# A change to a kernel

A Trainium2 kernel in Tile for eight cores. Each change is traced through the code before it is run; then its result is given, and at the end why.

## The inputs

From the reference program:

~~~python
kernel_name = 'mk_adj_resnorm_d2_adj_256_c4acf1'
~~~

The reference program's inputs, by name, type and shape, before any split over the cores:

~~~text
x: bfloat16 [128, 128, 256]
adj: bfloat16 [128, 128, 128]
L0_gnn_w_se: bfloat16 [3, 256]
L0_gnn_b_se: bfloat16 [3]
L0_gnn_conv1_w: bfloat16 [256, 256, 1]
L0_gnn_bn1_g: bfloat16 [256]
L0_gnn_bn1_b: bfloat16 [256]
L0_gnn_bn1_m: bfloat16 [256]
L0_gnn_bn1_v: bfloat16 [256]
L0_gnn_conv2_w: bfloat16 [256, 256, 17]
L0_gnn_bn2_g: bfloat16 [256]
L0_gnn_bn2_b: bfloat16 [256]
L0_gnn_bn2_m: bfloat16 [256]
L0_gnn_bn2_v: bfloat16 [256]
L0_gnn_w_msg: bfloat16 [256, 256]
L0_gnn_b_msg: bfloat16 [256]
L0_gnn_w_ih: bfloat16 [768, 512]
L0_gnn_b_ih: bfloat16 [768]
L0_gnn_w_hh: bfloat16 [768, 256]
L0_gnn_b_hh: bfloat16 [768]
L1_gnn_weight: bfloat16 [256, 256]
L1_gnn_bias: bfloat16 [256]
~~~

## The kernel

This version passes the check below.

~~~python
import concourse.bass as bass
import concourse.tile as tile
from concourse import mybir
BF = mybir.dt.bfloat16
F32 = mybir.dt.float32
AF = mybir.ActivationFunctionType
OP = mybir.AluOpType
EPS = 1e-5
LV = 2
Q = 1 << LV
MB = 128 // Q
PADM = 8 // Q
M = MB + 2 * PADM
NB = 16
GB = 4
NG = NB // GB
GROUPS = [(0, 4), (4, 4), (8, 4), (12, 2), (14, 2)]
TAPS = 17
def bitrev(v):
    r = 0
    for _ in range(LV):
        r = (r << 1) | (v & 1)
        v >>= 1
    return r
def input_shard_spec():
    a = ("core_a", "core_b", "hbm")
    return {"x": (a, None, None), "adj": (a, None, None)}
def fir_leaves(taps, phases, sub, depth):
    if depth == 0:
        return [(taps, phases[0])]
    a, b = taps[0::2], taps[1::2]
    s = [t | (b[i] if i < len(b) else frozenset()) for i, t in enumerate(a)]
    e, o = phases[0::2], phases[1::2]
    ze = e[1:] + [(e[0][0], e[0][1] + 1)]
    d0 = lambda: [sub(u, v) for u, v in zip(e, o)]
    d2 = lambda: [sub(u, v) for u, v in zip(ze, o)]
    return (fir_leaves(a, d0(), sub, depth - 1) + fir_leaves(s, o, sub, depth - 1)
            + fir_leaves(b, d2(), sub, depth - 1))
def kernel(tc, ins, outs):
    nc = tc.nc
    V, G, A, T = nc.vector, nc.gpsimd, nc.scalar, nc.tensor
    ins = {k: v[tuple(slice(None) for _ in v.shape)] for k, v in ins.items()}
    out = outs[0][:, :, :]
    x, adj = ins["x"], ins["adj"]
    groups = [list(range(8))]
    from contextlib import ExitStack
    with ExitStack() as es:
        cp = es.enter_context(tc.tile_pool(name="const", bufs=1))
        wk = es.enter_context(tc.tile_pool(name="work", bufs=2))
        w1 = es.enter_context(tc.tile_pool(name="work1", bufs=1))
        big = es.enter_context(tc.tile_pool(name="big", bufs=1))
        pcv = es.enter_context(tc.tile_pool(name="pcv", bufs=1, space=bass.MemoryType.PSUM))
        pm = es.enter_context(tc.tile_pool(name="pm", bufs=5, space=bass.MemoryType.PSUM))
        def bank(name):
            return pm.tile([128, 512], F32, name=name, tag="mm")
        def bankb(name):
            return pm.tile([128, 1024], BF, name=name, tag="mm")
        xs = [cp.tile([128, GB, 256], BF, name=f"xs{g}") for g in range(NG)]
        adjn = cp.tile([128, NB, 128], BF, name="adjn")
        w1n = cp.tile([128, 2, 256], BF, name="w1n")
        wmn = cp.tile([128, 2, 256], BF, name="wmn")
        w2n = big.tile([128, 2, 256 * TAPS], BF, name="w2n", offset=0)
        wihn = cp.tile([128, 6, 512], BF, name="wihn")
        whhn = cp.tile([128, 6, 256], BF, name="whhn")
        wL = cp.tile([128, 2, 256], BF, name="wL")
        wsen = cp.tile([3, 256], BF, name="wsen")
        rows = cp.tile([32, 128], BF, name="rows")
        bmsg = cp.tile([128, 256], BF, name="bmsg")
        bL = cp.tile([128, 256], BF, name="bL")
        bse = cp.tile([128, 3], BF, name="bse")
        S, C = nc.sync, nc.scalar
        ident = cp.tile([128, 128], BF, name="ident")
        V.memset(ident[:], 1.0)
        G.affine_select(out=ident[:], in_=ident[:], compare_op=OP.is_equal, fill=0.0, base=0,
                        pattern=[[-1, 128]], channel_multiplier=1)
        G.dma_start(out=wsen[:], in_=ins["L0_gnn_w_se"])
        r = 0
        rowof = {}
        for nm in ("bn1_g", "bn1_b", "bn1_m", "bn1_v", "bn2_g", "bn2_b", "bn2_m", "bn2_v", "b_ih", "b_hh"):
            t = ins["L0_gnn_" + nm]
            n = t.shape[0] // 128
            rowof[nm] = r
            (G, C)[r // 2 % 2].dma_start(out=rows[r:r + n, :], in_=t.rearrange("(t p) -> t p", p=128))
            r += n
        nrow = r
        def ldx(g):
            S.dma_start(out=xs[g][:], in_=x[GB * g:GB * g + GB].rearrange("b n d -> n b d"))
        ldx(0)
        S.dma_start(out=w1n[:], in_=ins["L0_gnn_conv1_w"].rearrange("(t p) i k -> p t (i k)", p=128))
        ldx(1)
        ldx(2)
        ldx(3)
        w2src = ins["L0_gnn_conv2_w"].rearrange("(t p) i k -> p t (i k)", p=128)
        def ldw2(h):
            for t in range(2):
                sl = slice(h * 128 * TAPS, (h + 1) * 128 * TAPS)
                S.dma_start(out=w2n[:, t, sl], in_=w2src[:, t, sl])
        ldw2(0)
        S.dma_start(out=wmn[:], in_=ins["L0_gnn_w_msg"].rearrange("(t p) i -> p t i", p=128))
        ldw2(1)
        S.dma_start(out=bmsg[:], in_=ins["L0_gnn_b_msg"].unsqueeze(0).to_broadcast([128, 256]))
        S.dma_start(out=bse[:], in_=ins["L0_gnn_b_se"].unsqueeze(0).to_broadcast([128, 3]))
        S.dma_start(out=adjn[:], in_=adj.rearrange("b n m -> n b m"))
        S.dma_start(out=whhn[:], in_=ins["L0_gnn_w_hh"].rearrange("(t p) i -> p t i", p=128))
        S.dma_start(out=wihn[:], in_=ins["L0_gnn_w_ih"].rearrange("(t p) i -> p t i", p=128))
        S.dma_start(out=wL[:], in_=ins["L1_gnn_weight"].rearrange("(t p) o -> p t o", p=128))
        S.dma_start(out=bL[:], in_=ins["L1_gnn_bias"].unsqueeze(0).to_broadcast([128, 256]))
        perm = cp.tile([128, 128], BF, name="perm")
        V.tensor_copy(perm[:].rearrange("p (q m) -> p q m", m=MB)[:, 0], ident[:, 0::Q])
        for q in range(1, Q):
            V.tensor_copy(perm[:].rearrange("p (q m) -> p q m", m=MB)[:, q], ident[:, bitrev(q)::Q])
        invp = cp.tile([128, 128], BF, name="invp")
        pi_ = bankb("pinv")
        T.transpose(pi_[:, 0:128], perm[:], ident[:])
        V.tensor_copy(invp[:], pi_[:, 0:128])
        mhalf = cp.tile([128, 8], F32, name="mhalf")
        V.memset(mhalf[:], -0.5)
        hp = cp.tile([128, 2, Q, NB, M], BF, name="hp")
        for kt in range(2):
            v = hp[:, kt].rearrange("p q b m -> p (q b) m")
            V.memset(v[:, :, 0:PADM], 0.0)
            V.memset(v[:, :, PADM + MB:M], 0.0)
        pv = bankb("pv")
        T.transpose(pv[:, 0:nrow], rows[0:nrow, :], ident[0:nrow, 0:nrow])
        vec = cp.tile([128, nrow], F32, name="vec")
        V.tensor_copy(vec[:], pv[:, 0:nrow])
        def vc(nm, n=2, off=0):
            return vec[:, rowof[nm] + off:rowof[nm] + off + n]
        sc = {}
        for k in ("1", "2"):
            s_ = cp.tile([128, 2], F32, name="scale" + k)
            b_ = cp.tile([128, 2], F32, name="bias" + k)
            V.tensor_scalar(s_[:], vc(f"bn{k}_v"), EPS, None, OP.add)
            G.tensor_tensor(s_[:], s_[:], mhalf[:, 0:2], OP.pow)
            V.tensor_tensor(s_[:], s_[:], vc(f"bn{k}_g"), OP.mult)
            V.tensor_tensor(b_[:], s_[:], vc(f"bn{k}_m"), OP.mult)
            V.tensor_tensor(b_[:], vc(f"bn{k}_b"), b_[:], OP.subtract)
            sc[k] = (s_, b_)
        brz = cp.tile([128, 4], F32, name="brz")
        V.tensor_tensor(brz[:], vc("b_ih", 4), vc("b_hh", 4), OP.add)
        V.tensor_scalar(brz[:, 0:2], brz[:, 0:2], 0.5, None, OP.mult)
        V.tensor_scalar(brz[:, 2:4], brz[:, 2:4], -0.5, None, OP.mult)
        evac_ctr = [0]
        def evac(o, i):
            evac_ctr[0] += 1
            if evac_ctr[0] % 2:
                A.copy(o, i)
            else:
                V.tensor_copy(o, i)
        def wtrans(dst, nat, n_ot, n_kt):
            for kt in range(n_kt):
                for o0 in range(0, n_ot, 8):
                    n = min(8, n_ot - o0)
                    p = bankb("wt")
                    for j in range(n):
                        T.transpose(p[:, 128 * j:128 * j + 128], nat[:, o0 + j, 128 * kt:128 * kt + 128], ident[:])
                    evac(dst[:, kt, 128 * o0:128 * (o0 + n)], p[:, 0:128 * n])
        w1T = cp.tile([128, 2, 256], BF, name="w1T")
        wmT = cp.tile([128, 2, 256], BF, name="wmT")
        wseT = cp.tile([128, 2, 4], BF, name="wseT")
        wihT = cp.tile([128, 4, 768], BF, name="wihT")
        whhT = cp.tile([128, 2, 768], BF, name="whhT")
        wtrans(w1T, w1n, 2, 2)
        wtrans(wmT, wmn, 2, 2)
        pse = bankb("pse")
        for kt in range(2):
            T.transpose(pse[:, 4 * kt:4 * kt + 3], wsen[:, 128 * kt:128 * kt + 128], ident[0:3, 0:3])
        V.tensor_copy(wseT[:, :, 0:3], pse[:, 0:8].rearrange("p (k c) -> p k c", c=4)[:, :, 0:3])
        xT = cp.tile([128, 2, NB * 128], BF, name="xT")
        xT2 = cp.tile([128, 2, NB * 128], BF, name="xT2")
        adjT = cp.tile([128, NB, 128], BF, name="adjT")
        nmpT = cp.tile([128, 2, NB * 128], BF, name="nmpT")
        tabL = cp.tile([128, NB, 32], BF, name="tabL")
        tabR = cp.tile([128, NB, 32], BF, name="tabR")
        RBs = [cp.tile([128, 512], BF, name=f"RB{i}") for i in range(2)]
        for t_ in RBs:
            G.memset(t_[:], 0.0)
        V.memset(tabL[:], 0.0)
        V.memset(tabR[:], 0.0)
        V.memset(tabL[:, :, 14:16], -1.0)
        V.memset(tabR[:, :, 12:14], 1.0)
        def stage_x(g):
            p = bankb("px")
            for kt in range(2):
                for b in range(GB):
                    T.transpose(p[:, 512 * kt + 128 * b:512 * kt + 128 * b + 128],
                                xs[g][:, b, 128 * kt:128 * kt + 128], perm[:])
            sl = slice(512 * g, 512 * g + 512)
            V.tensor_copy(xT[:, :, sl], p[:].rearrange("p (k c) -> p k c", k=2))
            G.tensor_scalar(xT2[:, :, sl], xT[:, :, sl], 2.0, None, OP.mult)
            for ot in range(2):
                p = bank("pc1")
                for kt in range(2):
                    T.matmul(p[:], lhsT=w1T[:, kt, 128 * ot:128 * ot + 128], rhs=xT[:, kt, sl],
                             start=(kt == 0), stop=(kt == 1))
                A.activation(hp[:, ot, :, GB * g:GB * g + GB, PADM:PADM + MB].rearrange("p q b m -> p b q m"),
                             p[:].rearrange("p (b q m) -> p b q m", q=Q, b=GB), AF.Relu,
                             bias=sc["1"][1][:, ot:ot + 1], scale=sc["1"][0][:, ot:ot + 1])
        def stage_s():
            ps = bank("ps")
            for b in range(NB):
                for kt in range(2):
                    T.matmul(ps[:, 4 * b:4 * b + 3], lhsT=xT[:, kt, 128 * b:128 * b + 128], rhs=wseT[:, kt, 0:3],
                             start=(kt == 0), stop=(kt == 1))
            s = w1.tile([128, NB, 3], F32, name="s")
            s2 = w1.tile([128, NB, 3], F32, name="s2")
            sq = w1.tile([128, NB, 1], F32, name="sq")
            V.tensor_tensor(s[:], ps[:, 0:4 * NB].rearrange("p (b c) -> p b c", c=4)[:, :, 0:3],
                            bse[:].unsqueeze(1).to_broadcast([128, NB, 3]), OP.add)
            tl, tr = tabL[:], tabR[:]
            V.tensor_copy(tr[:, :, 0:3], s[:])
            V.tensor_tensor(tr[:, :, 6:9], s[:], tr[:, :, 0:3], OP.subtract)
            V.tensor_copy(tr[:, :, 3:6], tr[:, :, 0:3])
            V.tensor_copy(tr[:, :, 9:12], tr[:, :, 6:9])
            for c, o in ((0, 0), (3, 6), (6, 0), (9, 6)):
                V.tensor_scalar(tl[:, :, c:c + 3], tr[:, :, o:o + 3], 2.0, None, OP.mult)
            V.tensor_tensor(s2[:], s[:], s[:], OP.mult)
            V.tensor_tensor(sq[:], s2[:, :, 0:1], s2[:, :, 1:2], OP.add)
            V.tensor_tensor(sq[:], sq[:], s2[:, :, 2:3], OP.add)
            V.tensor_copy(tr[:, :, 14:15], sq[:])
            V.tensor_tensor(tr[:, :, 15:16], sq[:], tr[:, :, 14:15], OP.subtract)
            V.tensor_scalar(tl[:, :, 12:14], tr[:, :, 14:16], -1.0, None, OP.mult)
        def stage_msg(g):
            ap_ = wk.tile([128, GB, Q, MB], BF, name="ap_")
            for q in range(Q):
                G.tensor_copy(ap_[:, :, q], adjn[:, GB * g:GB * g + GB, bitrev(q)::Q])
            p = bankb("pa")
            for b in range(GB):
                T.transpose(p[:, 128 * b:128 * b + 128], ap_[:, b].rearrange("p q m -> p (q m)"), ident[:])
            A.copy(adjT[:, GB * g:GB * g + GB].rearrange("p b n -> p (b n)"), p[:, 0:512])
            tl, tr = tabL[:, GB * g:GB * g + GB], tabR[:, GB * g:GB * g + GB]
            pt = bankb("pt")
            T.transpose(pt[:, 0:128], tl.rearrange("p b c -> p (b c)"), ident[:])
            T.transpose(pt[:, 128:256], tr.rearrange("p b c -> p (b c)"), invp[:])
            LT = wk.tile([128, 128], BF, name="LT")
            V.tensor_copy(LT[:], pt[:, 0:128])
            RB = RBs[g % 2]
            for b in range(GB):
                A.copy(RB[32 * b:32 * b + 32, 128 * b:128 * b + 128], pt[32 * b:32 * b + 32, 128:256])
            pd = bank("pd")
            T.matmul(pd[:], lhsT=LT[:], rhs=RB[:], start=True, stop=True)
            ex = wk.tile([128, 512], BF, name="ex")
            A.activation(ex[:], pd[:], AF.Exp)
            at = wk.tile([128, GB, 128], BF, name="at")
            G.tensor_tensor(at[:].rearrange("p b n -> p (b n)"), ex[:],
                            adjT[:, GB * g:GB * g + GB].rearrange("p b n -> p (b n)"), OP.mult)
            msg = wk.tile([128, GB, 256], BF, name="msg")
            for h in range(GB // 2):
                p = bank("pm_")
                for b2 in range(2):
                    for kt in range(2):
                        T.matmul(p[:, 256 * b2:256 * b2 + 256], lhsT=xT[:, kt, 128 * (GB * g + 2 * h + b2):128 * (GB * g + 2 * h + b2 + 1)],
                                 rhs=wmT[:, kt], start=(kt == 0), stop=(kt == 1))
                V.tensor_tensor(msg[:, 2 * h:2 * h + 2], p[:].rearrange("p (b d) -> p b d", b=2),
                                bmsg[:].unsqueeze(1).to_broadcast([128, 2, 256]), OP.add)
            V.tensor_scalar(msg[:], msg[:], 0.0, None, OP.max)
            for dt in range(2):
                p = bank("pn")
                for b in range(GB):
                    T.matmul(p[:, 128 * b:128 * b + 128], lhsT=msg[:, b, 128 * dt:128 * dt + 128],
                             rhs=at[:, b].rearrange("p (m h j) -> p j h m", h=2, j=2), start=True, stop=True)
                A.copy(nmpT[:, dt, 512 * g:512 * g + 512], p[:])
        slots = {}
        def add_slot(s):
            slots[s] = len(slots)
        for k in range(TAPS):
            add_slot(frozenset([k]))
        for k in range(0, 16, 2):
            add_slot(frozenset([k, k + 1]))
        for k in range(0, 16, 4):
            add_slot(frozenset([k, k + 2]))
        for k in range(0, 16, 4):
            add_slot(frozenset([k + 1, k + 3]))
        for k in range(0, 16, 4):
            add_slot(frozenset([k, k + 1, k + 2, k + 3]))
        NS = len(slots)
        w2T = cp.tile([128, 2, NS, 256], BF, name="w2T")
        def stage_w2(kt):
            for k0 in range(0, TAPS, 4):
                n = min(4, TAPS - k0)
                p = bankb("w2")
                for k in range(n):
                    for ot in range(2):
                        nat = w2n[:, ot].rearrange("p (i k) -> p i k", k=TAPS)
                        T.transpose(p[:, 256 * k + 128 * ot:256 * k + 128 * ot + 128],
                                    nat[:, 128 * kt:128 * kt + 128, k0 + k], ident[:])
                evac(w2T[:, kt, k0:k0 + n].rearrange("p k o -> p (k o)"), p[:, 0:256 * n])
            W = w2T[:, kt]
            V.tensor_tensor(W[:, 17:25], W[:, 0:16:2], W[:, 1:16:2], OP.add)
            V.tensor_tensor(W[:, 25:29], W[:, 0:16:4], W[:, 2:16:4], OP.add)
            G.tensor_tensor(W[:, 29:33], W[:, 1:16:4], W[:, 3:16:4], OP.add)
            V.tensor_tensor(W[:, 33:37], W[:, 17:25:2], W[:, 18:25:2], OP.add)
        sig = []
        def stage_pre(b0, nb):
            cache = {}
            n = [0]
            def ap(view):
                t, sh = view
                return t, sh
            def sub(u, v):
                key = (u, v)
                if key in cache:
                    return cache[key]
                (ku, su), (kv, sv) = u, v
                lu, lv = lens[ku] - su, lens[kv] - sv
                ln = min(lu, lv)
                sig.append(wk.tile([128, 2, nb, M], BF, name=f"sig{n[0]}"))
                k = ("s", len(sig) - 1)
                lens[k] = ln
                n[0] += 1
                (G if n[0] % 3 == 0 else V).tensor_tensor(
                    src(k)[:, :, :, 0:ln], src(ku)[:, :, :, su:su + ln], src(kv)[:, :, :, sv:sv + ln], OP.subtract)
                cache[key] = (k, 0)
                return cache[key]
            lens = {("h", p): M for p in range(Q)}
            def src(k):
                if k[0] == "h":
                    return hp[:, :, bitrev(k[1]), b0:b0 + nb, :]
                return sig[k[1]][:]
            lv = fir_leaves([frozenset([k]) for k in range(TAPS)], [(("h", p), 0) for p in range(Q)], sub, LV)
            return [(taps, lambda kt, i, k=k, sh=sh: src(k)[:, kt, :, sh + i:sh + i + MB])
                    for taps, (k, sh) in lv]
        xcT = {}
        def stage_conv(g, ot, leaves):
            b0, nb = GROUPS[g]
            W_, LW = 128 * nb, nb * MB
            cs = slice(128 * b0, 128 * b0 + W_)
            if ot == 0:
                xcT[g] = wk.tile([128, 2, W_], BF, name="xc")
            xc = xcT[g]
            pc = pcv.tile([128, 3, 512], F32, name="pc")
            m1 = wk.tile([128, 3, LW], F32, name="m1")
            u = wk.tile([128, 3, 2, LW], BF, name="u")
            for j1 in (0, 2, 1):
                for j2 in (0, 2, 1):
                    taps, view = leaves[3 * j1 + j2]
                    o = pc[:, j1, LW * j2:LW * j2 + LW].rearrange("p (b m) -> p b m", m=MB)
                    mm = [(i, kt) for kt in range(2) for i in range(len(taps))]
                    for c, (i, kt) in enumerate(mm):
                        T.matmul(o, lhsT=w2T[:, kt, slots[taps[i]], 128 * ot:128 * ot + 128],
                                 rhs=view(kt, i), start=(c == 0), stop=(c == len(mm) - 1))
                A.copy(m1[:, j1], pc[:, j1, LW:2 * LW])
                pj = pc[:, j1, 0:4 * LW].rearrange("p (h c) -> p h c", c=2 * LW)[:, :, 0:LW]
                V.tensor_tensor(u[:, j1], pj, m1[:, j1].unsqueeze(1).to_broadcast([128, 2, LW]), OP.add)
            v = wk.tile([128, W_], BF, name="v")
            vv = v[:].rearrange("p (b q m) -> p q b m", q=Q, m=MB)
            uv = u[:].rearrange("p a h (b m) -> p (a h) b m", m=MB)
            V.tensor_tensor(vv, uv[:, 0:4], uv[:, 2:6], OP.add)
            v2 = wk.tile([128, W_], BF, name="v2")
            V.scalar_tensor_tensor(v2[:], v[:], sc["2"][0][:, ot:ot + 1], xT[:, ot, cs], OP.mult, OP.add)
            A.activation(xc[:, ot], v2[:], AF.Relu, bias=sc["2"][1][:, ot:ot + 1])
        yT_t = {}
        def stage_gate(g):
            b0, nb = GROUPS[g]
            W_ = 128 * nb
            cs = slice(128 * b0, 128 * b0 + W_)
            def mm(p, c0, parts):
                ks = []
                if "h" in parts:
                    ks += [(whhT[:, kt], xT[:, kt, cs]) for kt in range(2)]
                if "i" in parts:
                    ks += [(wihT[:, 2 + kt], nmpT[:, kt, cs]) for kt in range(2)]
                    ks += [(wihT[:, kt], xcT[g][:, kt]) for kt in range(2)]
                for c, (w, r_) in enumerate(ks):
                    T.matmul(p, lhsT=w[:, c0:c0 + 128], rhs=r_, start=(c == 0), stop=(c == len(ks) - 1))
            yT = wk.tile([128, 2, W_], BF, name="yT")
            yT_t[g] = yT
            rr = wk.tile([128, 2, W_], BF, name="rr")
            zz = wk.tile([128, 2, W_], BF, name="zz")
            nn = wk.tile([128, 2, W_], BF, name="nn")
            tt = w1.tile([128, 2, W_], F32, name="tt")
            for ot in range(2):
                p = bank("pr")[:, 0:W_]
                mm(p, 128 * ot, "hi")
                A.activation(rr[:, ot], p, AF.Tanh, bias=brz[:, ot:ot + 1], scale=0.5)
                V.tensor_scalar(rr[:, ot], rr[:, ot], 0.5, 0.5, OP.mult, OP.add)
            for ot in range(2):
                p = bank("ph")[:, 0:W_]
                mm(p, 512 + 128 * ot, "h")
                V.scalar_tensor_tensor(tt[:, ot], p, vc("b_hh", 1, 4 + ot), rr[:, ot], OP.add, OP.mult)
            for ot in range(2):
                p = bank("pi")[:, 0:W_]
                mm(p, 512 + 128 * ot, "i")
                V.tensor_tensor(tt[:, ot], p, tt[:, ot], OP.add)
                A.activation(nn[:, ot], tt[:, ot], AF.Tanh, bias=vc("b_ih", 1, 4 + ot))
            for ot in range(2):
                p = bank("pz")[:, 0:W_]
                mm(p, 256 + 128 * ot, "hi")
                A.activation(zz[:, ot], p, AF.Tanh, bias=brz[:, 2 + ot:3 + ot], scale=-0.5)
            V.tensor_scalar(zz[:], zz[:], 0.5, 0.5, OP.mult, OP.add)
            V.tensor_tensor(nn[:], nn[:], xT[:, :, cs], OP.subtract)
            V.tensor_tensor(nn[:], nn[:], zz[:], OP.mult)
            V.tensor_tensor(yT[:], xT2[:, :, cs], nn[:], OP.add)
        wLc = cp.tile([128, 2, 256], BF, name="wLc")
        def stage_wL():
            ones = cp.tile([128, 128], BF, name="ones")
            V.memset(ones[:], 1.0 / 256)
            p = bank("pw")
            for kt in range(2):
                T.matmul(p[:, 0:256], lhsT=ones[:], rhs=wL[:, kt], start=(kt == 0), stop=(kt == 1))
            for kt in range(2):
                V.scalar_tensor_tensor(wLc[:, kt], p[:, 0:256], -1.0, wL[:, kt], OP.mult, OP.add)
        def rstd_of(mv, nb, name):
            ve = wk.tile([128, nb], F32, name=name + "v")
            rs = wk.tile([128, nb], F32, name=name)
            nm = wk.tile([128, nb], F32, name=name + "n")
            V.tensor_scalar(ve[:], mv[:, :, 1], EPS, None, OP.add)
            G.tensor_tensor(rs[:], ve[:], mhalf[:, 0:nb], OP.pow)
            V.scalar_tensor_tensor(nm[:], mv[:, :, 0], -1.0, rs[:], OP.mult, OP.mult)
            return rs, nm
        def stage_out(g):
            b0, nb = GROUPS[g]
            last = g == len(GROUPS) - 1
            yT = yT_t[g]
            py = bankb("py")
            for b in range(nb):
                for kt in range(2):
                    T.transpose(py[:, 256 * b + 128 * kt:256 * b + 128 * kt + 128],
                                yT[:, kt, 128 * b:128 * b + 128], ident[:])
            st = wk.tile([128, nb, 6], F32, name="st")
            mv = wk.tile([128, nb, 2], F32, name="mv")
            for b in range(nb):
                V.bn_stats(st[:, b], py[:, 256 * b:256 * b + 256])
                V.bn_aggr(mv[:, b], st[:, b])
            rs, nm = rstd_of(mv, nb, "rs")
            x1 = wk.tile([128, nb, 256], BF, name="x1")
            su = wk.tile([128, nb, 256], BF, name="su")
            for h in range(nb // 2):
                p = bank("pp")
                for b2 in range(2):
                    b = 2 * h + b2
                    for kt in range(2):
                        T.matmul(p[:, 256 * b2:256 * b2 + 256], lhsT=yT[:, kt, 128 * b:128 * b + 128],
                                 rhs=wLc[:, kt], start=(kt == 0), stop=(kt == 1))
                for b2 in range(2):
                    b = 2 * h + b2
                    A.activation(su[:, b], p[:, 256 * b2:256 * b2 + 256], AF.Copy, scale=rs[:, b:b + 1])
                    A.activation(x1[:, b], py[:, 256 * b:256 * b + 256], AF.Identity, bias=nm[:, b:b + 1],
                                 scale=rs[:, b:b + 1])
                (V if last else G).tensor_tensor(x1[:, 2 * h:2 * h + 2], x1[:, 2 * h:2 * h + 2],
                                                 bL[:].unsqueeze(1).to_broadcast([128, 2, 256]), OP.add)
            st2 = wk.tile([128, nb, 6], F32, name="st2")
            mv2 = wk.tile([128, nb, 2], F32, name="mv2")
            oN = wk.tile([128, nb, 256], BF, name="oN")
            for h in range(nb // 2):
                p = bank("po")
                for b2 in range(2):
                    b = 2 * h + b2
                    T.matmul(p[:, 256 * b2:256 * b2 + 256], lhsT=adjT[:, b0 + b], rhs=su[:, b],
                             start=True, stop=False)
                    T.matmul(p[:, 256 * b2:256 * b2 + 256], lhsT=invp[:], rhs=x1[:, b],
                             start=False, stop=True)
                for b2 in range(2):
                    b = 2 * h + b2
                    V.bn_stats(st2[:, b], p[:, 256 * b2:256 * b2 + 256])
                    V.bn_aggr(mv2[:, b], st2[:, b])
                rs2, nm2 = rstd_of(mv2[:, 2 * h:2 * h + 2], 2, "rt")
                for b2 in range(2):
                    b = 2 * h + b2
                    A.activation(oN[:, b], p[:, 256 * b2:256 * b2 + 256], AF.Identity, bias=nm2[:, b2:b2 + 1],
                                 scale=rs2[:, b2:b2 + 1])
            ev = big.tile([128, 8, nb * 256], BF, name=f"ev{nb}", offset=0)
            with tc.collective(replica_groups=groups, shared_outs=[ev[:]], sems=1) as cc:
                (recv,) = cc.sems
                cc.remote_dma_broadcast_einops(ev[:], oN[:].rearrange("p b d -> p (b d)"), remote_sem=recv,
                                               repeat="R p f -> S p R f")
                cc.wait_inc(recv, 16, acquire=[ev[:]])
            dst = out.rearrange("(r b) n d -> r n b d", r=8)
            for r in range(8):
                S.dma_start(out=dst[r, :, b0:b0 + nb], in_=ev[:, r].rearrange("p (b d) -> p b d", b=nb))
        for g in range(NG):
            stage_x(g)
        stage_w2(0)
        stage_w2(1)
        n = len(GROUPS)
        lv = {0: stage_pre(*GROUPS[0])}
        stage_s()
        stage_conv(0, 0, lv[0])
        stage_msg(0)
        stage_conv(0, 1, lv[0])
        stage_msg(1)
        wtrans(whhT, whhn, 6, 2)
        wtrans(wihT, wihn, 6, 4)
        stage_wL()
        for g in range(n):
            if g + 1 < n:
                lv[g + 1] = stage_pre(*GROUPS[g + 1])
                stage_conv(g + 1, 0, lv[g + 1])
            stage_gate(g)
            if g + 1 < n:
                stage_conv(g + 1, 1, lv[g + 1])
            if g < 2:
                stage_msg(g + 2)
            stage_out(g)
~~~

## The check

Each version is built for the chip and then run in the instruction-level simulator with its race detector on. The run must end, and the outputs must be finite and agree with the reference within bounds. A version can fail by a data race, a semaphore race, a deadlock, NaN or inf, wrong values, a read of memory that it has not written, or a refusal by the build. The simulator fills memory that was never written with NaN and refuses most reads of bytes that still belong to an earlier tile. Tile gives a tile its slot at its first write; tiles of one tag take their slots in the order in which the code first writes them, while other ready work may be reordered; a deadlock over slots is found when the kernel is built.

## Change 1, to the kernel above

~~~diff
--- before.py
+++ after.py
@@ -49,7 +49,7 @@
         wk = es.enter_context(tc.tile_pool(name="work", bufs=2))
         w1 = es.enter_context(tc.tile_pool(name="work1", bufs=1))
         big = es.enter_context(tc.tile_pool(name="big", bufs=1))
-        pcv = es.enter_context(tc.tile_pool(name="pcv", bufs=1, space=bass.MemoryType.PSUM))
+        pcv = es.enter_context(tc.tile_pool(name="pcv", bufs=3, space=bass.MemoryType.PSUM))
         pm = es.enter_context(tc.tile_pool(name="pm", bufs=5, space=bass.MemoryType.PSUM))
         def bank(name):
             return pm.tile([128, 512], F32, name=name, tag="mm")
@@ -80,7 +80,7 @@
             t = ins["L0_gnn_" + nm]
             n = t.shape[0] // 128
             rowof[nm] = r
-            (G, C)[r // 2 % 2].dma_start(out=rows[r:r + n, :], in_=t.rearrange("(t p) -> t p", p=128))
+            C.dma_start(out=rows[r:r + n, :], in_=t.rearrange("(t p) -> t p", p=128))
             r += n
         nrow = r
         def ldx(g):
@@ -120,26 +120,25 @@
             v = hp[:, kt].rearrange("p q b m -> p (q b) m")
             V.memset(v[:, :, 0:PADM], 0.0)
             V.memset(v[:, :, PADM + MB:M], 0.0)
-        pv = bankb("pv")
-        T.transpose(pv[:, 0:nrow], rows[0:nrow, :], ident[0:nrow, 0:nrow])
         vec = cp.tile([128, nrow], F32, name="vec")
-        V.tensor_copy(vec[:], pv[:, 0:nrow])
+        sc = {k: (cp.tile([128, 2], F32, name="scale" + k), cp.tile([128, 2], F32, name="bias" + k)) for k in "12"}
+        brz = cp.tile([128, 4], F32, name="brz")
         def vc(nm, n=2, off=0):
             return vec[:, rowof[nm] + off:rowof[nm] + off + n]
-        sc = {}
-        for k in ("1", "2"):
-            s_ = cp.tile([128, 2], F32, name="scale" + k)
-            b_ = cp.tile([128, 2], F32, name="bias" + k)
-            V.tensor_scalar(s_[:], vc(f"bn{k}_v"), EPS, None, OP.add)
-            G.tensor_tensor(s_[:], s_[:], mhalf[:, 0:2], OP.pow)
-            V.tensor_tensor(s_[:], s_[:], vc(f"bn{k}_g"), OP.mult)
-            V.tensor_tensor(b_[:], s_[:], vc(f"bn{k}_m"), OP.mult)
-            V.tensor_tensor(b_[:], vc(f"bn{k}_b"), b_[:], OP.subtract)
-            sc[k] = (s_, b_)
-        brz = cp.tile([128, 4], F32, name="brz")
-        V.tensor_tensor(brz[:], vc("b_ih", 4), vc("b_hh", 4), OP.add)
-        V.tensor_scalar(brz[:, 0:2], brz[:, 0:2], 0.5, None, OP.mult)
-        V.tensor_scalar(brz[:, 2:4], brz[:, 2:4], -0.5, None, OP.mult)
+        def stage_vec():
+            pv = bankb("pv")
+            T.transpose(pv[:, 0:nrow], rows[0:nrow, :], ident[0:nrow, 0:nrow])
+            V.tensor_copy(vec[:], pv[:, 0:nrow])
+            for k in ("1", "2"):
+                s_, b_ = sc[k]
+                V.tensor_scalar(s_[:], vc(f"bn{k}_v"), EPS, None, OP.add)
+                G.tensor_tensor(s_[:], s_[:], mhalf[:, 0:2], OP.pow)
+                V.tensor_tensor(s_[:], s_[:], vc(f"bn{k}_g"), OP.mult)
+                V.tensor_tensor(b_[:], s_[:], vc(f"bn{k}_m"), OP.mult)
+                V.tensor_tensor(b_[:], vc(f"bn{k}_b"), b_[:], OP.subtract)
+            V.tensor_tensor(brz[:], vc("b_ih", 4), vc("b_hh", 4), OP.add)
+            V.tensor_scalar(brz[:, 0:2], brz[:, 0:2], 0.5, None, OP.mult)
+            V.tensor_scalar(brz[:, 2:4], brz[:, 2:4], -0.5, None, OP.mult)
         evac_ctr = [0]
         def evac(o, i):
             evac_ctr[0] += 1
@@ -160,12 +159,11 @@
         wseT = cp.tile([128, 2, 4], BF, name="wseT")
         wihT = cp.tile([128, 4, 768], BF, name="wihT")
         whhT = cp.tile([128, 2, 768], BF, name="whhT")
-        wtrans(w1T, w1n, 2, 2)
-        wtrans(wmT, wmn, 2, 2)
-        pse = bankb("pse")
-        for kt in range(2):
-            T.transpose(pse[:, 4 * kt:4 * kt + 3], wsen[:, 128 * kt:128 * kt + 128], ident[0:3, 0:3])
-        V.tensor_copy(wseT[:, :, 0:3], pse[:, 0:8].rearrange("p (k c) -> p k c", c=4)[:, :, 0:3])
+        def stage_wse():
+            pse = bankb("pse")
+            for kt in range(2):
+                T.transpose(pse[:, 4 * kt:4 * kt + 3], wsen[:, 128 * kt:128 * kt + 128], ident[0:3, 0:3])
+            V.tensor_copy(wseT[:, :, 0:3], pse[:, 0:8].rearrange("p (k c) -> p k c", c=4)[:, :, 0:3])
         xT = cp.tile([128, 2, NB * 128], BF, name="xT")
         xT2 = cp.tile([128, 2, NB * 128], BF, name="xT2")
         adjT = cp.tile([128, NB, 128], BF, name="adjT")
@@ -187,7 +185,9 @@
                                 xs[g][:, b, 128 * kt:128 * kt + 128], perm[:])
             sl = slice(512 * g, 512 * g + 512)
             V.tensor_copy(xT[:, :, sl], p[:].rearrange("p (k c) -> p k c", k=2))
-            G.tensor_scalar(xT2[:, :, sl], xT[:, :, sl], 2.0, None, OP.mult)
+            G.tensor_scalar(xT2[:, :, sl], xT[:, :, sl], 2.0, 0.0, OP.mult, OP.add)
+        def stage_c1(g):
+            sl = slice(512 * g, 512 * g + 512)
             for ot in range(2):
                 p = bank("pc1")
                 for kt in range(2):
@@ -196,6 +196,7 @@
                 A.activation(hp[:, ot, :, GB * g:GB * g + GB, PADM:PADM + MB].rearrange("p q b m -> p b q m"),
                              p[:].rearrange("p (b q m) -> p b q m", q=Q, b=GB), AF.Relu,
                              bias=sc["1"][1][:, ot:ot + 1], scale=sc["1"][0][:, ot:ot + 1])
+        msgs = {}
         def stage_s():
             ps = bank("ps")
             for b in range(NB):
@@ -254,6 +255,9 @@
                 V.tensor_tensor(msg[:, 2 * h:2 * h + 2], p[:].rearrange("p (b d) -> p b d", b=2),
                                 bmsg[:].unsqueeze(1).to_broadcast([128, 2, 256]), OP.add)
             V.tensor_scalar(msg[:], msg[:], 0.0, None, OP.max)
+            msgs[g] = (msg, at)
+        def stage_nmp(g):
+            msg, at = msgs[g]
             for dt in range(2):
                 p = bank("pn")
                 for b in range(GB):
@@ -328,19 +332,19 @@
             if ot == 0:
                 xcT[g] = wk.tile([128, 2, W_], BF, name="xc")
             xc = xcT[g]
-            pc = pcv.tile([128, 3, 512], F32, name="pc")
             m1 = wk.tile([128, 3, LW], F32, name="m1")
             u = wk.tile([128, 3, 2, LW], BF, name="u")
             for j1 in (0, 2, 1):
+                pc = pcv.tile([128, 512], F32, name="pc")
                 for j2 in (0, 2, 1):
                     taps, view = leaves[3 * j1 + j2]
-                    o = pc[:, j1, LW * j2:LW * j2 + LW].rearrange("p (b m) -> p b m", m=MB)
+                    o = pc[:, LW * j2:LW * j2 + LW].rearrange("p (b m) -> p b m", m=MB)
                     mm = [(i, kt) for kt in range(2) for i in range(len(taps))]
                     for c, (i, kt) in enumerate(mm):
                         T.matmul(o, lhsT=w2T[:, kt, slots[taps[i]], 128 * ot:128 * ot + 128],
                                  rhs=view(kt, i), start=(c == 0), stop=(c == len(mm) - 1))
-                A.copy(m1[:, j1], pc[:, j1, LW:2 * LW])
-                pj = pc[:, j1, 0:4 * LW].rearrange("p (h c) -> p h c", c=2 * LW)[:, :, 0:LW]
+                A.copy(m1[:, j1], pc[:, LW:2 * LW])
+                pj = pc[:, 0:4 * LW].rearrange("p (h c) -> p h c", c=2 * LW)[:, :, 0:LW]
                 V.tensor_tensor(u[:, j1], pj, m1[:, j1].unsqueeze(1).to_broadcast([128, 2, LW]), OP.add)
             v = wk.tile([128, W_], BF, name="v")
             vv = v[:].rearrange("p (b q m) -> p q b m", q=Q, m=MB)
@@ -350,6 +354,7 @@
             V.scalar_tensor_tensor(v2[:], v[:], sc["2"][0][:, ot:ot + 1], xT[:, ot, cs], OP.mult, OP.add)
             A.activation(xc[:, ot], v2[:], AF.Relu, bias=sc["2"][1][:, ot:ot + 1])
         yT_t = {}
+        gst = {}
         def stage_gate(g):
             b0, nb = GROUPS[g]
             W_ = 128 * nb
@@ -368,7 +373,7 @@
             rr = wk.tile([128, 2, W_], BF, name="rr")
             zz = wk.tile([128, 2, W_], BF, name="zz")
             nn = wk.tile([128, 2, W_], BF, name="nn")
-            tt = w1.tile([128, 2, W_], F32, name="tt")
+            tt = wk.tile([128, 2, W_], F32, name="tt")
             for ot in range(2):
                 p = bank("pr")[:, 0:W_]
                 mm(p, 128 * ot, "hi")
@@ -378,6 +383,9 @@
                 p = bank("ph")[:, 0:W_]
                 mm(p, 512 + 128 * ot, "h")
                 V.scalar_tensor_tensor(tt[:, ot], p, vc("b_hh", 1, 4 + ot), rr[:, ot], OP.add, OP.mult)
+            gst[g] = (mm, yT, rr, zz, nn, tt, cs, W_)
+        def stage_gate2(g):
+            mm, yT, rr, zz, nn, tt, cs, W_ = gst[g]
             for ot in range(2):
                 p = bank("pi")[:, 0:W_]
                 mm(p, 512 + 128 * ot, "i")
@@ -408,6 +416,7 @@
             G.tensor_tensor(rs[:], ve[:], mhalf[:, 0:nb], OP.pow)
             V.scalar_tensor_tensor(nm[:], mv[:, :, 0], -1.0, rs[:], OP.mult, OP.mult)
             return rs, nm
+        ost = {}
         def stage_out(g):
             b0, nb = GROUPS[g]
             last = g == len(GROUPS) - 1
@@ -439,6 +448,10 @@
                                  scale=rs[:, b:b + 1])
                 (V if last else G).tensor_tensor(x1[:, 2 * h:2 * h + 2], x1[:, 2 * h:2 * h + 2],
                                                  bL[:].unsqueeze(1).to_broadcast([128, 2, 256]), OP.add)
+            ost[g] = (x1, su)
+        def stage_outb(g):
+            b0, nb = GROUPS[g]
+            x1, su = ost[g]
             st2 = wk.tile([128, nb, 6], F32, name="st2")
             mv2 = wk.tile([128, nb, 2], F32, name="mv2")
             oN = wk.tile([128, nb, 256], BF, name="oN")
@@ -468,27 +481,49 @@
             dst = out.rearrange("(r b) n d -> r n b d", r=8)
             for r in range(8):
                 S.dma_start(out=dst[r, :, b0:b0 + nb], in_=ev[:, r].rearrange("p (b d) -> p b d", b=nb))
-        for g in range(NG):
-            stage_x(g)
-        stage_w2(0)
-        stage_w2(1)
         n = len(GROUPS)
-        lv = {0: stage_pre(*GROUPS[0])}
-        stage_s()
-        stage_conv(0, 0, lv[0])
-        stage_msg(0)
-        stage_conv(0, 1, lv[0])
-        stage_msg(1)
-        wtrans(whhT, whhn, 6, 2)
-        wtrans(wihT, wihn, 6, 4)
-        stage_wL()
-        for g in range(n):
-            if g + 1 < n:
-                lv[g + 1] = stage_pre(*GROUPS[g + 1])
-                stage_conv(g + 1, 0, lv[g + 1])
-            stage_gate(g)
-            if g + 1 < n:
-                stage_conv(g + 1, 1, lv[g + 1])
-            if g < 2:
-                stage_msg(g + 2)
-            stage_out(g)
+        lv = {}
+        with tc.manual_schedule(engines={mybir.EngineType.PE}):
+            stage_x(0)
+            wtrans(w1T, w1n, 2, 2)
+            stage_x(1)
+            stage_c1(0)
+            stage_vec()
+            stage_x(2)
+            stage_c1(1)
+            stage_x(3)
+            stage_c1(2)
+            stage_c1(3)
+            stage_wse()
+            stage_s()
+            stage_w2(0)
+            wtrans(wmT, wmn, 2, 2)
+            stage_w2(1)
+            lv[0] = stage_pre(*GROUPS[0])
+            stage_conv(0, 0, lv[0])
+            stage_msg(0)
+            wtrans(whhT, whhn, 6, 2)
+            stage_conv(0, 1, lv[0])
+            stage_nmp(0)
+            wtrans(wihT, wihn, 6, 4)
+            stage_wL()
+            nm = 1
+            for g in range(n):
+                if g + 1 < n:
+                    lv[g + 1] = stage_pre(*GROUPS[g + 1])
+                    stage_conv(g + 1, 0, lv[g + 1])
+                if g:
+                    stage_out(g - 1)
+                if nm < NG:
+                    stage_msg(nm)
+                stage_gate(g)
+                if g + 1 < n:
+                    stage_conv(g + 1, 1, lv[g + 1])
+                if g:
+                    stage_outb(g - 1)
+                if nm < NG:
+                    stage_nmp(nm)
+                    nm += 1
+                stage_gate2(g)
+            stage_out(n - 1)
+            stage_outb(n - 1)
~~~

### Trace

1. The diff, hunk by hunk.
- `pcv` goes from `bufs=1` to 3.
- The ten `rows` loads all go on `C`.
- `vec`, `sc` and `brz` are only allocated at the top. Their writes, with the `pv` bank, move into `stage_vec`.
- `wseT` is written in `stage_wse`. The `w1T` and `wmT` transposes move to the end.
- The `xT2` operation gains `0.0` and `OP.add`.
- `stage_c1` is split out of `stage_x`, and `stage_nmp` out of `stage_msg` through `msgs`.
- `pc` becomes `[128, 512]` F32, one per `j1`.
- `tt` moves from `w1` to `wk`.
- `stage_gate2` and `stage_outb` are split off through `gst` and `ost`.
- A new driver runs under `tc.manual_schedule` for PE.

2. PSUM space. The old `pc` was 3 * 512 * 4 = 6144 bytes, or three banks. The new one is one 2048-byte bank times three slots. With `pm` at five banks the sum is 8. For `nb=4`, LW = 128 and the outputs sit at columns 0, 128 and 256. `pj` slices `0:512` and takes columns 0:128 and 256:384, both written. `m1` takes 128:256, also written. Each bank holds one accumulation group at a time: `j2` 0, 2, 1 run to `stop` in turn. For `nb=2`, `0:4 * LW` is 0:256, inside the bank.

3. SBUF space, because `tt` is doubled.
- Const, padded to 32 bytes: loaded inputs through `bL` 26368, `bse`, identities and `mhalf` 832, `hp` 2*4*16*36*2 = 9216, `vec`, scales and `brz` 288. `w1T`, `wmT`, `wseT`, `wihT` and `whhT` are 11296. `xT`, `xT2`, `adjT` and `nmpT` are 28672. Tables and RB are 4096, `w2T` 37888, `wLc` and `ones` 1280. The sum is 119936.
- `big` is 17408 and `w1` is now 448.
- Per `wk` buffer: message tiles 5376, ten `sig` tiles 5760, `xc` 2048, `m1` and `u` 3072, `v` and `v2` 2048. Then `yT`, `rr`, `zz` and `nn` are 8192, `tt` 4096, `x1`, `su` and `oN` 6144, and statistics 448. That is 37184, doubled 74368.
- The total is 212160 against about 208 KiB. It fits by a few hundred bytes, narrowly, given that the Trainium skill (SBUF) puts usable space at about 208 KiB.

4. The `rows` loads. Each writes its own rows `r:r + n`, 28 in all, and the transpose in `stage_vec` reads `rows[0:nrow]` after them in code order. Moving from `G` to `C` leaves data and shapes unchanged. Tile emits the waits.

5. `xT2`: 2x + 0 is the same value, and the operands remain SBUF on `G`. `tensor_scalar` with two scalars is already used on `V` here. Nothing is altered numerically.

6. Who writes `sc["1"]` before its first read? The driver runs `stage_x(0)`, `wtrans(w1T, w1n, 2, 2)`, `stage_x(1)`, `stage_c1(0)`, and then `stage_vec()`. In `stage_c1(0)` with `ot=0`, the activation takes `bias=sc["1"][1][:, ot:ot + 1], scale=sc["1"][0][:, ot:ot + 1]`. The two tiles come from the new `sc = {k: (cp.tile(...), cp.tile(...)) ...}` line, which only allocates. The first write is `V.tensor_scalar(s_[:], vc(f"bn{k}_v"), EPS, None, OP.add)` inside `stage_vec`, one call later. The `memset` calls above cover `hp`, `mhalf`, `ident`, the tables and `RB`, not these.

7. Could scheduling rescue it? Dependencies follow traced accesses: the ACT read comes first and the V write second, so the edge between them is write-after-read. It would hold `stage_vec` behind the activation, never the reverse. `manual_schedule` names PE alone, and a PE order gives no producer to an ACT operand. Both `ot` trips of group 0 therefore read a bias and scale that nothing has written. The tile has not had its first write, so it does not even hold a slot yet. Groups 1 to 3 come after `stage_vec` and would be right. With NaN fill, `hp` for batches 0..3 would be poisoned as well, but the read itself is met first.

8. Other moved reads.
- `w1T` is written before `stage_c1(0)`.
- `wseT` is written in `stage_wse` before `stage_s`.
- `wmT` is written before `stage_msg(0)`.
- `stage_w2(0)` uses input columns 0..127, loaded by `ldw2(0)`.
- `whhT` and `wihT` are ready before `stage_gate(0)`.
- `brz` and `sc["2"]` are read only after `stage_vec`.

9. `nmpT` in the loop. Before it, `stage_nmp(0)` has run. At g=0, `stage_gate(0)` reads group 0, then `stage_nmp(1)` writes 512..1023. At g=1, gate 1 reads that range and `stage_nmp(2)` follows. At g=2, `stage_nmp(3)` follows. At g=3 and g=4, columns 1536..1791 and 1792..2047 are present.

10. Rotation of `wk` tags. `msg` and `at` of one group are consumed by `stage_nmp` before the next `stage_msg`. `xc` for g+1 coexists with g: two slots. `yT` for g-1 is last read in `stage_out(g-1)`, with g written after it. `x1` and `su` end in `stage_outb` before the next pair. No tile with two later allocations is still awaiting a reader, so a PE cycle over these slots is not seen. `py` is released within `stage_out`, and five `mm` banks serve the rest. `ev` overlays `w2n` at offset 0, after `stage_w2(1)` has finished reading it.

11. Weighing. The SBUF sum is tight but fits, and PSUM is exactly full. The one certain fault, on every schedule, is the `sc["1"]` scale and bias read in `stage_c1(0)` before `stage_vec()`. The forecast is a read of never-written memory. NaN in `hp` would be its consequence, and a refusal by the builder for a tile without a slot is the less likely label.

Verdict before the run: it reads memory that it has not written, or goes out of bounds (chance of passing: 3 in 100).

### Result

The version read memory that it had not written, or went out of bounds.

~~~text
concourse.bass_interp.WorkerFailure: Worker process crashed during simulation: 1 (exit code 1), 2 (exit code 1), 3 (exit code 1), 4 (exit code 1), 5 (exit code 1), 6 (exit code 1), 7 (exit code 1), 8 (exit code 1)
Worker 1 raised RuntimeError: Attempt to read data for sbuf tensor bias1_177 (id: 29) accessed memory that's uninitialized
(The other workers' errors are in this exception's `raised`, and on stderr.)
~~~

## Trying a fix

Steps 6 and 7 found this fault: `bias1_177` is the tile named `"bias" + k` for `k` = "1", the activation's `bias` operand in `stage_c1(0)`, called ahead of `stage_vec()`. A repair must issue the writer first; exchanging those two calls does so and keeps every split and the `manual_schedule` region.

~~~diff
--- before.py
+++ after.py
@@ -488,6 +488,6 @@
             wtrans(w1T, w1n, 2, 2)
             stage_x(1)
+            stage_vec()
             stage_c1(0)
-            stage_vec()
             stage_x(2)
             stage_c1(1)
~~~

The writes of `vec`, `sc` and `brz` now precede every reader, so `stage_c1(0)` depends on those of `sc["1"]` by read-after-write. `stage_vec` needs only `rows`, `ident` and `mhalf`, all produced earlier in code, and its `pv` bank is released after one copy, so the five `mm` banks suffice. No space is added, and the failing version already built. The remaining risk is a later fault in the split loop that the early stop hid; the slot and `nmpT` orders of steps 9 and 10 hold. Chance of passing: 90 in 100.

The patched version passed the check.

The pass confirms that the read of `bias1_177` before its first write is gone and that the rest of the split driver runs clean behind it; nothing was run on a chip. The patch cures the fault. It gives up only PE's place for the first `stage_c1(0)` matmuls ahead of the `pv` transpose. By the code, `stage_vec()` could also stand before `stage_x(1)`; that order was not run. The other hunks passed only together, so none is proven alone.

## Why change 1 failed

The deciding rule follows from Tile's tracing of accesses in code order: a read traced first gets no dependency on a later write, and the later write must wait for the read. The `scale1` operand was equally unwritten, though the message names only the bias. In the kernel before the change, the inline computation of `sc` preceded every `stage_x` call.

On a chip (not run), group 0 would use whatever bytes SBUF held as scale and bias, so `hp` for batches 0 to 3 would be wrong without any error. The harm follows from the code.

The trace in hindsight. The forecast was right. Step 6 decided it, and step 7 gave the edge its direction. The recount agrees: 28 rows, eight PSUM banks, 37184 bytes per `wk` buffer, and a total of 212160 against about 208 KiB. Step 7's remark that the tile does not "hold a slot yet" did not mean a refusal by the build: the build finished and the simulator read a placed tensor. The failing run had already passed the build, which settled the tight SBUF sum there; the pass of the patched version bears out the `wk` rotation for the build and simulator. Step 11 placed the read ahead of NaN in `hp`, as the message shows.

To carry over. When inline setup code becomes a function while its tiles stay allocated at the top, find in the new call order the first reader of each tile and check that the writing call precedes it.
